# A change to a kernel

A Trainium2 kernel in raw Bass. Each change is traced through the code before it is run; then its result is given, and at the end why.

## The inputs

The reference program's inputs, by name, type and shape:

~~~text
x: float32 [128, 64, 128]
ctx_768: float32 [128, 64, 96]
g_xattn: float32 [2]
g_ffn: float32 [2]
L0_xattn_Wq: float32 [128, 512]
L0_xattn_Wk: float32 [96, 512]
L0_xattn_Wv: float32 [96, 512]
L0_xattn_Wo: float32 [512, 128]
L0_xattn_bo: float32 [128]
L0_ffn_gate_query: float32 [16, 128]
L0_ffn_log_temp: float32 []
L0_ffn_w1: float32 [16, 128, 512]
L0_ffn_b1: float32 [16, 512]
L0_ffn_w2: float32 [16, 512, 128]
L0_ffn_b2: float32 [16, 128]
L1_xattn_Wq: float32 [128, 1024]
L1_xattn_Wk: float32 [96, 1024]
L1_xattn_Wv: float32 [96, 1024]
L1_xattn_Wo: float32 [1024, 128]
L1_xattn_bo: float32 [128]
L1_ffn_Wr: float32 [128, 8]
L1_ffn_br: float32 [8]
L1_ffn_W1: float32 [8, 128, 128]
L1_ffn_b1: float32 [8, 128]
L1_ffn_W2: float32 [8, 128, 128]
L1_ffn_b2: float32 [8, 128]
~~~

## The kernel

This version passes the check below. Parts that the changes do not touch are left out, as marked.

~~~python
import itertools
from contextlib import ExitStack
import concourse.bass as bass
from concourse import mybir
F32 = mybir.dt.float32
F16 = mybir.dt.float16
U32 = mybir.dt.uint32
I32 = mybir.dt.int32
ALU = mybir.AluOpType
ACT = mybir.ActivationFunctionType
AX = mybir.AxisListType
P = 128
B, N, D, DC = 128, 64, 128, 96
NT = B * N // P
DH = 64
NE, CAP, DFF = 16, 32, 512
# ... lines 17 to 21 left out
class Step:
    def __init__(self, reg, mult, off):
        self.reg, self.mult, self.off = reg, mult, off
    def __add__(self, k):
        return Step(self.reg, self.mult, self.off + k)
    def __sub__(self, k):
        return self + (-k)
    def div(self, g):
        return Step(self.reg, self.mult // g, self.off // g)
    def mod(self, m):
        assert self.reg is None or self.mult % m == 0
        return self.off % m
    def inside(self, n):
        return True if self.reg is not None else 0 <= self.off < n
    def upto(self, n):
        return self if self.reg is not None or self.off <= n else Step(None, 0, n)
    def times(self, k, add=0):
        if self.reg is None:
            return self.off * k + add
        return self.reg * (self.mult * k) + (self.off * k + add)
    @property
    def value(self):
        return self.times(1)
# ... lines 45 to 47 left out
def wait(eng, sem, step, per=1, add=0):
    if isinstance(sem, Counter):
        sem, add = sem.handle, add + sem.start
    if step.reg is None and step.times(per, per + add) <= 0:
        return
    eng.wait_ge(sem, step.times(per, per + add))
def pipeline(eng, body, first, last, lo, hi, unroll):
# ... lines 55 to 57 left out
    for j in range(first, a):
        body(Step(None, 0, j))
    if n:
        with eng.Fori(0, n) as i:
            for u in range(unroll):
                body(Step(i, unroll, a + u))
    for j in range(b, last):
        body(Step(None, 0, j))
# ... lines 66 to 68 left out
def _build(nc, whole, I, out):
# ... lines 70 to 88 left out
    def load_all(eng, s, pairs):
        for to, frm in pairs:
            eng.dma_start(to, frm).then_inc(s, 16)
# ... lines 92 to 119 left out
    places = nc.dram_tensor("places", [B, NE * CAP], F16).ap()
# ... lines 121 to 150 left out
    def gates_scalar(e, s):
# ... lines 152 to 155 left out
        e.activation(half_g[:], tanh_g[:, 3:4], ACT.Copy, scale=1.0 / TOPK)
    def split(e_act, e_dve, s, k, raw, hi, lo):
        if e_act is not None:
            e_act.activation(hi, raw, ACT.Copy).then_inc(s["w_hi"], 1)
# ... lines 160 to 165 left out
    def matmul3(e, to, left, right, start=True, stop=True, **flags):
        three = products((left, right))
        for n, (a, b) in enumerate(three):
            last = e.matmul(to, a, b, start=start and n == 0, stop=stop and n == 2, **flags)
        return last
    NORM_STAGES = 6
    def queue_norm(e, s, lnt, part, tiles, stage=None):
# ... lines 173 to 190 left out
        for k in range(3):
            if stage in (None, 3 + k):
# ... lines 193 to 197 left out
                to = rstd[:, tiles] if k == 2 else y
                e.scalar_tensor_tensor(to, b, 1.5, y, ALU.add, ALU.mult).then_inc(s["v"], 1)
# ... lines 200 to 204 left out
    def fold_weights(s, G, raw, wqT, wkT, wvT, AT, Bw, psW, psA, psB):
# ... lines 206 to 236 left out
        def parts(g, hl):
            return [(psA[0:DC].rearrange("p h (k d) -> p h k d", d=D),
                     AT[:, hl, g].rearrange("p (k h) d -> p h k d", h=2)),
                    (psB[0:DC].rearrange("p h (k d) -> p h k d", d=D), Bw[:, hl, g])]
        def scalar(e):
            for g in range(G):
# ... lines 243 to 245 left out
                e.activation(wqT[:], psW[:, 0], ACT.Copy).then_inc(s["wT_scalar"], 1)
                e.activation(wkT[:], psW[:, 1, :, 0:DC], ACT.Copy).then_inc(s["wT_scalar"], 1)
                for n, (frm, to) in enumerate(parts(g, 0)):
                    e.wait_ge(s["fold"], 2 * g + n + 1)
                    e.activation(to, frm, ACT.Copy).then_inc(s["fold_hi"], 1)
        def vector(e, meanwhile):
            for g in range(G):
# ... lines 253 to 258 left out
                for n, ((frm, to), (_, hi)) in enumerate(zip(parts(g, 1), parts(g, 0))):
                    e.wait_ge(s["fold_hi"], 2 * g + n + 1)
                    e.tensor_tensor(to, frm, hi, ALU.subtract).then_inc(s["fold_lo"], 1)
        return tensor, scalar, vector
    def attention(tag, G, Wq, Wk, Wv, Wo, bo, gate, ew=None, rw=None):
# ... lines 264 to 267 left out
        with ExitStack() as c:
# ... lines 269 to 295 left out
            if first:
                with ExitStack() as cw:
# ... lines 298 to 312 left out
                    with nc.Block() as block:
                        @block.sync
                        def _(e):
# ... lines 316 to 320 left out
                            load_w1(e, Step(None, 0, 0))
                            load_x(e, 8, 16)
                            load_w2(e, Step(None, 0, 0))
# ... lines 324 to 349 left out
                        def _(e):
                            def tokens(e):
                                e.wait_ge(s["x0"], 16)
                                for t in range(8):
                                    queue_stats(e, Step(None, 0, t)).then_inc(s["stats"], 1)
# ... lines 355 to 414 left out
            with nc.Block() as block:
                @block.sync
                def _(e):
# ... lines 418 to 478 left out
                    for j in range(U + 2):
                        body(Step(None, 0, j))
# ... lines 481 to 487 left out
                def _(e):
                    def body(j):
# ... lines 490 to 500 left out
                        def keys(a, b):
                            wait(e, s[f"uc{b}"], a.key() - 1)
                            for h in range(4 * b, 4 * b + 4):
                                to = slice(P * (h % 4), P * (h % 4) + P)
                                for n, (al, cl) in enumerate(((0, 0), (0, 1), (1, 0))):
                                    for m in range(2):
                                        last = e.matmul(psU[half(m), b, to], AT[:, al, a.g, h, half(m)],
# ... lines 508 to 555 left out
                        if first and nx.on:
                            for hl in range(2):
                                for m in range(2):
                                    last = e.transpose(psC[half(m), hl, :], cc[:, nx.tp, hl, half(m)], ident16[:])
# ... lines 560 to 579 left out
                def _(e):
                    def body(j):
                        a, a1, a2, a3 = (Unit(j, k) for k in range(4))
                        def value_hi(a, b, name):
                            wait(e, s["V" + name], a.j)
                            wait(e, s["PV"], a.j - 2)
                            e.activation(vB[:, a.par, 0, b].rearrange("p k d -> p (k d)"), a.values(b),
                                         ACT.Copy).then_inc(s["vh" + name], 1)
                        nx = Unit(j, -1) if first else a
                        def tokens():
                            if nx.opens:
                                wait(e, s["X"], nx.t)
                                wait(e, s["S"], nx.j - G - 1)
                                e.activation(xT[:, nx.tp, :], psX, ACT.Copy).then_inc(s["xt"], 1)
                        if first and nx.on:
                            wait(e, s["C"], nx.t - 2)
                            e.activation(cc[:, nx.tp, 0, 0:DC], tile_of(nx.t, ctx32), ACT.Copy).then_inc(s["chi"], 1)
# ... lines 597 to 600 left out
                        def key_copy(b):
                            wait(e, s["S"], a.j - 2)
                            wait(e, s[f"U{b}"], a.key())
                            e.activation(u[:, a.slot, 4 * b:4 * b + 4].rearrange("p h l -> p (h l)"),
                                         psU[:, b, :], ACT.Copy).then_inc(s[f"uc{b}"], 1)
# ... lines 606 to 625 left out
                        if a2.on:
                            wait(e, s["mul"], a2.j)
                            wait(e, s[f"pt{a2.par}"], ring_of(a2.j, 2, a2.par) - 1, 16)
                            e.activation(Ph[:, a2.par, 0].rearrange("p k t -> p (k t)"),
                                         E[:, a2.four].rearrange("p h l -> p (h l)"), ACT.Copy)\
                             .then_inc(s["phi"], 1)
                        if first and nx.on:
# ... lines 633 to 635 left out
                            e.activation(cT[:, nx.ring], psC[0:DC], ACT.Copy).then_inc(s["ct"], 1)
# ... lines 637 to 646 left out
                def _(e):
                    def body(j):
# ... lines 649 to 657 left out
                        if first and a.on:
# ... lines 659 to 661 left out
                            hi, lo = (w[:, hl, bass.ds(n.value, 1), :].rearrange("p e f -> p (e f)") for hl in range(2))
# ... lines 663 to 688 left out
                def _(e):
# ... lines 690 to 729 left out
                    if first:
                        def span(lo, hi, ahead=()):
                            with e.Fori(0, (hi - lo) // 4) as i:
                                for u in range(4):
                                    body(Step(i, 4, lo + u), ahead)
                        e.wait_ge(s["x8"], 16)
                        for j in range(4):
                            body(Step(None, 0, j), (8 + j, 9 + j))
                        norm(1, slice(8, 16))
                        e.wait_ge(s["x16"], 16)
                        for j in range(4, 8):
                            body(Step(None, 0, j), range(3 * j, 3 * j + 4))
                        e.wait_ge(s["x32"], 64)
                        for part, lo in ((2, 8), (3, 24), (4, 40)):
                            if lo == 24:
                                e.wait_ge(s["x48"], 64)
                            for j in range(lo, lo + NORM_STAGES):
                                body(Step(None, 0, j), (24,) if j < 40 else ())
                                norm(part, slice(lo + 8, lo + 24), j - lo)
                            if lo < 40:
                                for j in range(lo + 6, lo + 8):
                                    body(Step(None, 0, j), (24,))
                                span(lo + 8, lo + 16, (24,))
                        span(46, U - 2)
                        for j in range(U - 2, U + 4):
                            body(Step(None, 0, j))
                    else:
                        for t in range(NT - 8, NT):
                            queue_stats(e, Step(None, 0, t)).then_inc(s["stats"], 1)
# ... lines 759 to 772 left out
    def expert_choice(tag, gate, ew):
        with ExitStack() as c:
            idx16 = sb(c, "idx16", [P, NE * CAP], F16)
# ... lines 776 to 779 left out
    def select_tokens(tag, ew, idx16, gate_slot, tok_slot):
        s = Sems(tag)
        temp = ew.temp
        with ExitStack() as c:
# ... lines 784 to 788 left out
            AB = sb(c, "ABs", [DC, 2, 2, 2, 8 * D], F16)
# ... lines 790 to 812 left out
            def keep_keys(e, q, bank):
# ... lines 814 to 817 left out
                e.activation(ust[:, n % UR, :, h, :], bank.rearrange("p (t k) -> p t k", k=P),
                             ACT.Copy).then_inc(s["kept"], 1)
            psZ = ps(c, "psZ", [P, NE, N], F32)
            with ExitStack() as cl:
# ... lines 822 to 831 left out
                HT = NT // 2
# ... lines 833 to 837 left out
                folded = [psF[0:DC].rearrange("p h (k d) -> p h k d", d=D)] \
                    + [AT[:, hl].rearrange("p (k h) d -> p h k d", h=2) for hl in range(2)]
                with nc.Block() as block:
# ... lines 841 to 854 left out
                    def _(e):
# ... lines 856 to 865 left out
                        def by_batch(hf):
                            e.wait_ge(s["l"], hf + 1)
                            for k in range(NE):
                                for side in range(2):
                                    rows = slice(64 * side, 64 * side + 64)
                                    to = slice(64 * side + HT * hf, 64 * side + HT * hf + HT)
                                    e.matmul(psZ[to, k, :], L[rows, hf, :, k], ident32[rows, rows], start=True, stop=True)
                        e.wait_ge(s["gqc"], 1)
                        e.transpose(psG, gqc[:], ident32[0:NE, 0:NE]).then_inc(s["gqT"], 1)
                        for j in range(STEPS):
                            par = j % 2
                            e.wait_ge(s["x_lo"], j + 1)
                            if j >= 2:
                                e.wait_ge(s["xT"], j - 1)
                            for hl in range(2):
                                for k in range(LT):
                                    last = e.transpose(psX[:, par, hl, k, :], xh[:, j % XR, hl, k, :], ident16[:])
# ... lines 883 to 917 left out
                    def _(e):
                        def hi(j):
                            if j >= XR:
                                e.wait_ge(s["X"], j - XR + 1)
                            e.activation(xh[:, j % XR, 0], x[:, LT * j:LT * j + LT, :], ACT.Copy).then_inc(s["x_hi"], 1)
                        hi(0)
                        e.wait_ge(s["gqT"], 1)
                        e.activation(gq[:, 0], psG, ACT.Copy).then_inc(s["gq_hi"], 1)
# ... lines 926 to 928 left out
                        for j in range(STEPS):
                            if j + XR < STEPS:
                                hi(j + XR)
                            if j == 2:
                                e.wait_ge(s["wF"], 1)
                                e.activation(wT[:, 0].rearrange("p k d -> p (k d)"), psF[:, 0], ACT.Copy)\
                                 .then_inc(s["wT"], 1)
                                e.activation(wT[:, 1, :, 0:DC], psF[:, 1].rearrange("p (k d) -> p k d", d=P)[:, :, 0:DC],
                                             ACT.Copy).then_inc(s["wT"], 1)
                            if j == 4:
                                e.wait_ge(s["fold"], 1)
                                e.activation(folded[1], folded[0], ACT.Copy).then_inc(s["fold_hi"], 1)
# ... lines 941 to 944 left out
                    def _(e):
                        for j in range(STEPS):
                            e.wait_ge(s["x_hi"], j + 1)
                            e.tensor_tensor(xh[:, j % XR, 1], x[:, LT * j:LT * j + LT, :], xh[:, j % XR, 0], ALU.subtract)\
                             .then_inc(s["x_lo"], 1)
# ... lines 950 to 991 left out
            ROUNDS = CAP // 8
# ... lines 993 to 995 left out
            i32 = sb(c, "i32", [P, NE, CAP], U32)
            vals = sb(c, "vals", [P, NE, CAP], F32)
            idx32 = sb(c, "idx32", [P, NE, CAP], F32)
# ... lines 999 to 1007 left out
            def folded(which, g, hl):
                to = AB[:, which, hl, g]
                return to.rearrange("p (k h d) -> p h k d", h=2, d=D) if which == 0 else \
                    to.rearrange("p (h k d) -> p h k d", h=2, d=D)
            with nc.Block() as block:
                @block.sync
                def _(e):
# ... lines 1015 to 1022 left out
                    for side in range(2):
                        for hl in range(2):
                            e.dma_start(by_side[1][side][:, hl], share16[64 * side:64 * side + 64, hl])\
                             .then_inc(s["shares"], 16)
                    e.wait_ge(s["idx16"], 1)
                    for side in range(2):
                        e.dma_start(by_side[0][side], idx16[64 * side:64 * side + 64, :]).then_inc(s["places"], 16)
# ... lines 1030 to 1053 left out
                def _(e):
                    def fold(k):
                        which, g = rest[k]
                        e.wait_ge(s["wF2"], k + 1)
                        if which == 0:
                            e.activation(wT[:, 0].rearrange("p k d -> p (k d)"), psF[:, 0], ACT.Copy)
                        e.activation(wT[:, 1, :, 0:DC], psF[:, 1].rearrange("p (k d) -> p k d", d=P)[:, :, 0:DC],
                                     ACT.Copy).then_inc(s["wT2"], 1)
                    def fold_hi(k):
                        e.wait_ge(s["fold2"], k + 1)
                        e.activation(folded(*rest[k], 0), psF[0:DC].rearrange("p h (k d) -> p h k d", d=D), ACT.Copy)\
                         .then_inc(s["fold_hi2"], 1)
                    def fold_lo(k):
                        e.wait_ge(s["fold_rest"], k + 1)
                        e.activation(folded(*rest[k], 1), psF[0:DC].rearrange("p h (k d) -> p h k d", d=D), ACT.Copy)\
# ... lines 1069 to 1090 left out
                def _(e):
                    done = itertools.count(1)
                    def tree_over_e(frm, op, to):
                        e.tensor_tensor(tree, frm[:, 0:8], frm[:, 8:16], op).then_inc(s["it"], 1)
                        e.wait_ge(s["it"], next(done))
                        e.tensor_tensor(tree[:, 0:4], tree[:, 0:4], tree[:, 4:8], op).then_inc(s["it"], 1)
                        e.wait_ge(s["it"], next(done))
                        e.tensor_tensor(tree[:, 0:2], tree[:, 0:2], tree[:, 2:4], op).then_inc(s["it"], 1)
                        e.wait_ge(s["it"], next(done))
                        e.tensor_tensor(to, tree[:, 0], tree[:, 1], op).then_inc(s["it"], 1)
                        e.wait_ge(s["it"], next(done))
                    def rows_to_one():
                        e.tensor_reduce(rmax[:, 1], lg[:], AX.X, ALU.add).then_inc(s["it"], 1)
# ... lines 1104 to 1107 left out
                        e.tensor_tensor(lg[:, halves[1]], lg[:, halves[1]], over_n(rmax[:, 1], 1), ALU.mult).then_inc(s["it"], 1)
                        e.wait_ge(s["it"], next(done))
                    e.tensor_copy(lg[:, halves[0]], psZ[:, halves[0]]).then_inc(s["it"], 1)
                    e.wait_ge(s["it"], next(done))
                    e.tensor_tensor(tree, lg[:, halves[0]], psZ[:, halves[1]], ALU.max).then_inc(s["it"], 1)
                    e.wait_ge(s["it"], next(done))
                    e.tensor_tensor(tree[:, 0:4], tree[:, 0:4], tree[:, 4:8], ALU.max).then_inc(s["it"], 1)
                    e.wait_ge(s["it"], next(done))
                    e.tensor_tensor(tree[:, 0:2], tree[:, 0:2], tree[:, 2:4], ALU.max).then_inc(s["it"], 1)
                    e.wait_ge(s["it"], next(done))
                    e.tensor_tensor(total[:], tree[:, 0], tree[:, 1], ALU.max).then_inc(s["it"], 1)
# ... lines 1119 to 1123 left out
                    e.tensor_reduce(rmax[:, 0], lg[:], AX.X, ALU.max).then_inc(s["it"], 1)
# ... lines 1125 to 1223 left out
    def run_experts(tag, gate, ew, idx16, gate_slot, tok_slot):
# ... lines 1225 to 1227 left out
        GB = 16
        GT = GB * N // P
        ROWS = GB * CAP
        RT = ROWS // P
        NG = B // GB
        with ExitStack() as c:
# ... lines 1234 to 1236 left out
            pick = sb(c, "pick", [P, 2, P], F16)
            rows16 = sb(c, "rows16", [P, NE * CAP], F16)
            EARLY = GT + 1
            sel = sb(c, "sel", [P, 2, NE * CAP], F16)
            xg = [shared[:].rearrange("p (l e c) -> p l e c", l=2, e=NE),
                  sb(c, "xg", [P, 2, NE, ROWS], F16)]
            g32 = sb(c, "g32", [P, FT, ROWS], F32)
            h = sb(c, "h", [P, 2, 2, FT, ROWS], F16)
            put = sb(c, "put", [P, RT, P], F16)
            lnt = sb(c, "lnte", [P, 4, NT], F32)
            eo32 = sb(c, "eo32", [P, RT, D], F32)
            eo = sb(c, "eo", [P, 2, RT, D], F16)
            psH = ps(c, "psH", [P, 4, 512], F32)
            psE = ps(c, "psE", [P, RT, D], F32)
            psA = ps(c, "psA", [P, 2, RT, D], F32)
            psR = ps(c, "psR", [P, 512], F32)
            with nc.Block() as block:
                @block.sync
                def _(e):
                    for n in seeded.values():
                        e.sem_inc(n.handle, n.start)
            def flat(G, per, off):
                return Step(None, 0, G * per + off)
            class At:
                def __init__(self, G, e):
                    self.G, self.e = G, e
                    self.par = e % 2
                    self.j = flat(G, NE, e)
                    self.k, self.bp = (e + 1) // 2, (e + 1) % 2
                    self.t = flat(G, GT, GT + self.k)
                def has(self, off):
                    return 0 <= NE * self.G + self.e + off < NE * NG
                def has_tile(self, off):
                    return GT * (self.G + 1) + self.k + off < NT
                def expert(self, off):
                    return (self.e + off) % NE
                def group(self, off):
                    return self.G + (self.e + off) // NE
                def rows(self, hl, off):
                    return xg[self.group(off) % 2][:, hl, self.expert(off), :]
            def gathered(parity, hl, batch):
                return xg[parity][:, hl, :, CAP * batch:CAP * batch + CAP]
            def rows_of(at):
                parity = (at.G + 1 + at.k // GT) % 2
                return [gathered(parity, at.bp, (at.k % GT) * 2 + side) for side in range(2)]
            def all_steps(eng, body):
                for e in (-1, 0):
                    body(At(0, e))
                for G in range(NG):
                    for e in range(1, NE + 1):
                        body(At(G, e))
            with nc.Block() as block:
                @block.sync
                def _(e):
                    def body(t):
                        wait(e, s["sel"], t - 1)
                        wait(e, s["rows"], t - EARLY - 1, 32)
                        for side in range(2):
                            e.dma_start(rows16[64 * side:64 * side + 64, :],
                                        places[bass.ds(t.times(2, side), 1)].broadcast_to([N, NE * CAP]))\
                             .then_inc(s["rows"], 16)
                    def load_shares(G):
                        wait(e, s["bias"], Step(None, 0, G - 1))
                        for q in range(2):
                            for k, hl in enumerate((0, 1, 0)):
                                rows = shares[hl, :, GB * G:GB * G + GB].rearrange("e (r q s) n -> q e r (s n)", q=2, s=2)
                                e.dma_start(weigh[64 * q + NE * k:64 * q + NE * k + NE], rows[q]).then_inc(s["weigh"], 16)
                    load_shares(0)
                    for k in range(EARLY, NT):
                        if k % GT == 3:
                            load_shares(k // GT)
                        body(Step(None, 0, k))
                    wait(e, s["H"], flat(NG - 2, NE, NE - 1), FT)
                    load_all(e, s["next"], [(AB1[:, 0].rearrange("p l g k -> p (l g k)"), folds[0].rearrange("p l g k -> p (l g k)")),
                                            (AB1[:, 1].rearrange("p l g k -> p (l g k)"), folds[1].rearrange("p l g k -> p (l g k)")),
                                            (cT1[:, 0].rearrange("p h t -> p (h t)"), context_T[0]),
                                            (u1[:, 1].rearrange("p h l -> p (h l)"), keys_ahead[0])])
                    e.wait_ge(s["next"], 64)
                @block.tensor
                def _(e):
                    def batch_rows(par):
                        e.matmul(psR[:], pick[:, par, :], idx16[:], start=True, stop=True).then_inc(s["R"], 1)
                    def take(par, hl, banks):
                        for side, to in enumerate(banks):
                            q = slice(64 * side, 64 * side + 64)
# ... lines 1322 to 1339 stand in the diff
                        if a.has_tile(0):
                            if a.bp == 0:
                                wait(e, s["sel"], a.t)
                                wait(e, s["x_hi"], a.t)
                            else:
                                wait(e, s["x_lo"], a.t)
                                wait(e, s["g_0"], a.t, 2, -1)
                            wait(e, s["gelu"], j, FT)
                            take(tpar, a.bp, (psR[:], psH[:, 3, :]))
                        if a.has(1):
                            if a.e % NE == NE - 1:
                                t = a.t - 1
                                wait(e, s["g_0"], t, 2)
                                wait(e, s["g_1"], t, 2)
                            for ft in range(FT):
                                wait(e, s["gelu"], j, FT, ft + 1 - FT)
                                if ft == 3:
                                    if a.has_tile(0):
                                        wait(e, s["g_1"], a.t, 2, a.bp - 1)
                                    else:
                                        wait(e, s["g_1"], Step(None, 0, NT - 1), 2)
                                last = matmul3(e, psH[:, ft, :],
                                               [w1[:, hl, a.expert(1), ft * P:ft * P + P] for hl in range(2)],
                                               [a.rows(hl, 1) for hl in range(2)])
                                last.then_inc(s["H"], 1)
                        if a.has(0):
                            wait(e, s["h_lo"], j, 2)
                            wait(e, s["gated"], j - 1)
                        for r in range(RT):
                            if a.has(0):
                                for ft in range(FT):
                                    last = matmul3(e, psE[:, r, :],
                                                   [h[:, par, hl, ft, r * P:r * P + P] for hl in range(2)],
                                                   [w2[:, hl, a.expert(0), ft, :] for hl in range(2)],
                                                   r == ft == 0, ft == FT - 1, skip_group_check=True)
                        if a.has(0):
                            last.then_inc(s["E"], 1)
                        if a.has(-1):
                            wait(e, s["put"], j - 1, RT)
                            wait(e, s["eo_lo"], j - 1)
                            if a.e == 1:
                                wait(e, seeded["xadd"], flat(a.G, 1, -1))
                                wait(e, s["weigh"], flat(a.G, 1, 0), 96)
                                for r in range(RT):
                                    for bp in range(2):
                                        rows = slice(64 * bp, 64 * bp + 3 * NE)
                                        last = e.matmul(psA[:, bp, r, :], weigh[rows, r, :], b2[rows], start=r == 0, stop=False, skip_group_check=True)
                                last.then_inc(s["bias"], 1)
                            for r in range(RT):
                                for hl in range(2):
                                    for bp in range(2):
                                        rows = slice(64 * bp, 64 * bp + 64)
                                        last = e.matmul(psA[:, bp, r, :], put[rows, r, :], eo[rows, hl, r, :],
                                                        start=False,
                                                        stop=a.e == NE and hl == 1, skip_group_check=True)
                            last.then_inc(s["A"], 1)
# ... lines 1396 to 1416 stand in the diff
                            wait(e, s["g"], a.t, 2, a.bp - 1)
                            e.activation(rows_of(a)[1], psH[:, 3, :].rearrange("p (e c) -> p e c", c=CAP), ACT.Copy)\
                             .then_inc(s["g_1"], 1)
                        for ft in range(FT):
                            if ft == 2 and a.bp == 1 and a.has_tile(1):
                                tpar = (a.k + 1) % 2
                                wait(e, s["ln"], a.t + 1)
                                wait(e, s["g"], a.t - 1, 2)
                                e.activation(xn[:, tpar, 0], xnf[:, tpar], ACT.Copy).then_inc(s["x_hi"], 1)
                            if ft == 2 and a.has(-1):
                                wait(e, s["gated"], j - 1)
                                wait(e, seeded["A"], j - 2)
                                e.activation(eo[:, 0], eo32[:], ACT.Copy).then_inc(s["eo_hi"], 1)
                            if a.has(1):
                                wait(e, s["H"], j + 1, FT, ft + 1 - FT)
                                if ft % 2 == 0:
                                    wait(e, s["h_lo"], j, 2, ft // 2 - 1)
                                e.activation(g32[:, ft, :], psH[:, ft, :], ACT.Gelu_apprx_tanh,
                                             bias=b1T[:, a.expert(1) * FT + ft:a.expert(1) * FT + ft + 1]).then_inc(s["gelu"], 1)
                                if ft % 2 == 1:
                                    wait(e, s["gelu"], j + 1, FT, ft + 1 - FT)
                                    wait(e, s["E"], j - 1)
                                    e.activation(h[:, 1 - par, 0, ft - 1:ft + 1, :], g32[:, ft - 1:ft + 1, :],
                                                 ACT.Copy).then_inc(s["h_hi"], 1)
                    all_steps(e, body)
                @block.vector
                def _(e):
                    def queue_pick(t, par):
                        wait(e, s["R"], t - 2)
                        e.tensor_copy(pick[:, par].rearrange("p (b n) -> p b n", n=N),
                                      ident16[:].rearrange("p (q t) -> p q t", q=2)[:, :, bass.ds(t.value, 1)]
                                      .broadcast_to([P, 2, N])).then_inc(s["pick"], 1)
                    def queue_tile(t, par):
                        wait(e, s["x_lo"], t - 2)
                        e.tensor_scalar(xnf[:, par], tile_of(t, x), column_of(t, mean), column_of(t, rstd),
                                        ALU.subtract, ALU.mult).then_inc(s["ln"], 1)
                    def split_tile(t, par):
                        wait(e, s["x_hi"], t)
                        e.tensor_tensor(xn[:, par, 1], xnf[:, par], xn[:, par, 0], ALU.subtract)\
                         .then_inc(s["x_lo"], 1)
                    def select(t, par, early):
                        if early:
                            wait(e, s["R"], t)
                        else:
                            wait(e, s["rows"], t - EARLY, 32)
                        wait(e, s["g"], t - 2, 2)
                        e.tensor_scalar(sel[:, par, :], psR[:] if early else rows16[:], token_of_p[:], None,
                                        ALU.is_equal).then_inc(s["sel"], 1)
# ... lines 1465 to 1480 stand in the diff
                        def h_low(q):
                            if a.has(1):
                                wait(e, s["h_hi"], j + 1, 2, q - 1)
                                wait(e, s["E"], j - 1)
                                e.tensor_tensor(h[:, 1 - par, 1, 2 * q:2 * q + 2, :], g32[:, 2 * q:2 * q + 2, :],
                                                h[:, 1 - par, 0, 2 * q:2 * q + 2, :], ALU.subtract)\
                                 .then_inc(s["h_lo"], 1)
                        if a.has_tile(0):
                            gathered_rows(a.t, a.bp, rows_of(a)[0], psR[:])
                        if a.has(-1):
                            wait(e, s["E"], j - 1)
                            wait(e, s["eo_lo"], j - 2)
                            g4 = gate_slot[:, a.expert(-1), a.group(-1) * RT:a.group(-1) * RT + RT]
                            e.tensor_tensor(eo32[:], psE[:], g4.unsqueeze(2).broadcast_to([P, RT, D]),
                                            ALU.mult).then_inc(s["gated"], 1)
                        if next_tile:
                            queue_tile(a.t + 1, (a.k + 1) % 2)
                        if a.e == 1 and a.G > 0:
                            residual(a.G, -1)
                        if a.has(-1):
                            wait(e, seeded["A"], j - 2)
                            for r in range(RT):
                                e.tensor_scalar(put[:, r, :], iota[:],
                                                tok_slot[:, a.expert(-1), a.group(-1) * RT + r:a.group(-1) * RT + r + 1],
                                                None, ALU.is_equal).then_inc(s["put"], 1)
                        h_low(0)
                        if a.has(-1):
                            wait(e, s["eo_hi"], j - 1)
                            e.tensor_tensor(eo[:, 1], eo32[:], eo[:, 0], ALU.subtract)\
                             .then_inc(s["eo_lo"], 1)
                        if next_tile:
                            select(a.t + 1, (a.k + 1) % 2, False)
                        h_low(1)
                        if next_tile:
                            split_tile(a.t + 1, (a.k + 1) % 2)
                        if a.G == NG - 1 and 4 <= a.e < 4 + 2 * NORM_STAGES and a.e % 2 == 0:
                            stage = (a.e - 4) // 2
                            queue_norm(e, s, lnt, 0, ready1, stage)
                            if stage == NORM_STAGES - 1:
                                queue_shift(e, s, 0, ready1, nmr1)
                        if a.G > 0:
                            if a.e == 2:
                                group_stats(a.G, -1, (0, 1))
                            elif 3 <= a.e <= 14 and a.e % 2 == 1:
                                group_stats(a.G, -1, (2 + (a.e - 3) // 2,))
                    def residual(G, off):
                        wait(e, seeded["A"], flat(G, NE, NE * off + NE - 1))
                        for q in range(2):
                            xs = x[:].rearrange("p (t h) d -> p t h d", h=2)\
                                [:, bass.ds(flat(G, RT, RT * off).value, RT), q, :]
                            last = e.scalar_tensor_tensor(xs, psA[:, q], gate, xs, ALU.mult, ALU.add)
                        last.then_inc(s["xadd"], 1)
                    def group_stats(G, off, tiles):
                        wait(e, seeded["xadd"], flat(G, 1, off))
                        for k in tiles:
                            queue_stats(e, flat(G, GT, GT * off + k))
                    all_steps(e, body)
                    residual(NG - 1, 0)
        s.close()
    class RoutedWeights:
        def __init__(self, c):
            self.s = Sems("rw")
            self.w = sb(c, "rw", [P, NE1, 2, D], F32)
            self.wr = sb(c, "rwr", [P, NE1], F32)
            self.br = sb(c, "rbr", [P, NE1], F32)
            self.bias = sb(c, "rbias", [64, TOPK + 1, D], F32)
        def clear(self, e):
            e.memset(self.bias[:], 0.0).then_inc(self.s["clear"], 1)
        def load_small(self, e, n):
            if n == 0:
                e.wait_ge(self.s["clear"], 1)
                load_all(e, self.s["small"], [(self.wr[:], I["L1_ffn_Wr"])])
            elif n == 1:
                load_all(e, self.s["small"], [(self.br[:], I["L1_ffn_br"].partition_broadcast(P))])
            else:
                half, k, layer = (n - 2) // 4, (n - 2) // 2 % 2, (n - 2) % 2
                r = 32 * half + NE1 * k
                to = self.bias[r:r + NE1, TOPK if layer else k]
                frm = I[f"L1_ffn_b{layer + 1}"]
                load_all(e, self.s["small"], [(to, frm)])
# ... lines 1561 to 1566 left out
    def routed(tag, rw, so):
        s = Sems(tag)
        TS = 2
# ... lines 1570 to 1573 left out
        with ExitStack() as c:
# ... lines 1575 to 1601 left out
            psH = ps(c, "psHr", [P, 2, TS, TOPK * D], F32)
# ... lines 1603 to 1612 left out
            with nc.Block() as block:
                @block.sync
                def _(e):
                    def store(lo, hi):
                        e.dma_start(ov[:, bass.ds(lo.value, hi), :], x[:, bass.ds(lo.value, hi), :]).then_inc(so, 16)
                    def body(j):
# ... lines 1619 to 1623 left out
                        if slot == 1 and (j - 9).inside(STEPS):
                            wait(e, s["res"], j - 6)
                            store(Step((j - 9).reg, (j - 9).mult * TS, (j - 9).off * TS), 4 * TS)
# ... lines 1627 to 1631 left out
                    for lo, hi in zip(edges, edges[1:]):
                        e.wait_ge(s["res"], hi // TS)
                        store(Step(None, 0, lo), hi - lo)
# ... lines 1635 to 1664 left out
                def _(e):
                    def body(j):
# ... lines 1667 to 1681 left out
                        if now:
# ... lines 1683 to 1685 left out
                            for t in range(TS):
                                for bp in range(2):
                                    e.matmul(psH[64 * bp:64 * bp + 64, par, t, :], of_b[:, j.mod(4), 2 * t + bp, :],
# ... lines 1689 to 1693 left out
                            for t in range(TS):
                                for k in range(TOPK):
                                    for bp in range(2):
                                        b = 2 * t + bp
                                        last = e.matmul(psH[64 * bp:64 * bp + 64, par, t, k * D:k * D + D],
# ... lines 1699 to 1719 left out
                    body(Step(None, 0, -1))
# ... lines 1721 to 1735 left out
                def _(e):
                    e.dma_start(x0[1::2, :], x[64:65, :, :]).then_inc(s["x0"], 16)
                    def body(j):
                        if (j + 1).inside(STEPS):
# ... lines 1740 to 1742 left out
                            e.activation(xT[:, par, :], psX[:, par, 0:TS * P], ACT.Copy).then_inc(s["xT"], 1)
                            wait(e, s["O"], j - 3)
                            e.activation(of_b[0:64, (j + 1).mod(4)],
                                         chosen[:, bass.ds((j + 1).times(2 * TS), 2 * TS)].unsqueeze(2)
                                         .broadcast_to([64, 2 * TS, N]), ACT.Copy).then_inc(s["of_b"], 1)
                        if j.inside(STEPS):
# ... lines 1749 to 1751 left out
                            e.activation(g[:, par].rearrange("p k d -> p (k d)"),
                                         psH[:, par].rearrange("p t f -> p (t f)"), ACT.Gelu, bias=zero_col[:])                             .then_inc(s["gelu"], 1)
# ... lines 1754 to 1762 left out
                    e.activation(erow[:], psA[0:1, 0:B * TOPK].rearrange("o (s k) -> o s k", k=BK), ACT.Copy)\
# ... lines 1764 to 1767 left out
                def _(e):
                    def body(j):
                        if (j + 2).inside(STEPS):
                            par = (j + 2).mod(2)
                            wait(e, s["X"], j)
                            for k in range(TS):
                                t = Step((j + 2).reg, (j + 2).mult * TS, (j + 2).off * TS + k)
# ... lines 1775 to 1800 left out
                    body(Step(None, 0, -2))
# ... lines 1802 to 1832 left out
                    body(Step(None, 0, -1))
# ... lines 1834 to 1865 left out
~~~

## The check

Each version is built for the chip and then run in the instruction-level simulator with its race detector on. The run must end, and the outputs must be finite and agree with the reference within bounds. A version can fail by a data race, a semaphore race, a deadlock, NaN or inf, wrong values, a read of memory that it has not written, or a refusal by the build. The simulator fills memory that was never written with NaN and refuses most reads of bytes that still belong to an earlier tile.

## Change 1, to the kernel above

~~~diff
--- before.py
+++ after.py
@@ -1322,18 +1322,19 @@
                             last = e.matmul(to, xn[q, par, hl, :], sel[q, par, :],
                                             start=True, stop=True)
                         last.then_inc(s["g"], 1)
-                    for k in range(GT + 1):
+                    wait(e, s["pick"], Step(None, 0, 0))
+                    batch_rows(0)
+                    for k in range(GT):
                         t = Step(None, 0, k)
-                        wait(e, s["pick"], t)
-                        wait(e, s["sel"], t - 1)
-                        batch_rows(k % 2)
-                        if k < GT:
-                            wait(e, s["sel"], t)
-                            wait(e, s["x_lo"], t)
-                            wait(e, s["g_0"], t - 1, 2)
-                            wait(e, s["g_1"], t - 1, 2)
-                            for hl in range(2):
-                                take(k % 2, hl, (psH[:, 2 * hl, :], psH[:, 2 * hl + 1, :]))
+                        wait(e, s["pick"], t + 1)
+                        wait(e, s["sel"], t)
+                        batch_rows((k + 1) % 2)
+                        wait(e, s["x_lo"], t)
+                        for hl in range(2):
+                            wait(e, s["g_1"], t - 1, 2, hl - 1)
+                            if hl:
+                                wait(e, s["g_0"], t - 1, 2)
+                            take(k % 2, hl, (psH[:, 2 * hl, :], psH[:, 2 * hl + 1, :]))
                     def body(a):
                         j, par = a.j, a.par
                         tpar = a.k % 2
@@ -1396,21 +1397,22 @@
                     all_steps(e, body)
                 @block.scalar
                 def _(e):
-                    for k in range(GT + 1):
+                    def high(k):
                         t = Step(None, 0, k)
                         wait(e, s["ln"], t)
                         wait(e, s["g"], t - 2, 2)
                         e.activation(xn[:, k % 2, 0], xnf[:, k % 2], ACT.Copy).then_inc(s["x_hi"], 1)
-                        if k < GT:
-                            for hl in range(2):
-                                wait(e, s["g"], t, 2, hl - 1)
-                                if hl == 0:
-                                    e.activation(gathered(0, hl, 2 * k),
-                                                 psH[:, 2 * hl, :].rearrange("p (e c) -> p e c", c=CAP), ACT.Copy)\
-                                     .then_inc(s["g_0"], 1)
-                                e.activation(gathered(0, hl, 2 * k + 1),
-                                             psH[:, 2 * hl + 1, :].rearrange("p (e c) -> p e c", c=CAP), ACT.Copy)\
-                                 .then_inc(s["g_1"], 1)
+                    def first_rows(k, hl, side):
+                        wait(e, s["g"], Step(None, 0, k), 2, hl - 1)
+                        e.activation(gathered(0, hl, 2 * k + side),
+                                     psH[:, 2 * hl + side, :].rearrange("p (e c) -> p e c", c=CAP), ACT.Copy)\
+                         .then_inc(s[f"g_{side}"], 1)
+                    high(0)
+                    for k in range(GT):
+                        high(k + 1)
+                        first_rows(k, 0, 0)
+                        first_rows(k, 0, 1)
+                        first_rows(k, 1, 1)
                     def body(a):
                         j, par = a.j, a.par
                         if a.has_tile(0):
@@ -1465,16 +1467,20 @@
                     def gathered_rows(t, hl, to, frm):
                         wait(e, s["g"], t, 2, hl - 1)
                         e.tensor_copy(to, frm.rearrange("p (e c) -> p e c", c=CAP)).then_inc(s["g_0"], 1)
-                    queue_pick(Step(None, 0, 0), 0)
-                    queue_tile(Step(None, 0, 0), 0)
-                    for k in range(EARLY):
-                        t = Step(None, 0, k)
-                        split_tile(t, k % 2)
-                        select(t, k % 2, True)
-                        if k < GT:
-                            queue_pick(t + 1, 1 - k % 2)
-                            queue_tile(t + 1, 1 - k % 2)
-                            gathered_rows(t, 1, gathered(0, 1, 2 * k), psH[:, 2, :])
+                    def first_pick(k):
+                        queue_pick(Step(None, 0, k), k % 2)
+                        queue_tile(Step(None, 0, k), k % 2)
+                    def first_select(k):
+                        split_tile(Step(None, 0, k), k % 2)
+                        select(Step(None, 0, k), k % 2, True)
+                    first_pick(0)
+                    first_select(0)
+                    first_pick(1)
+                    for k in range(GT):
+                        first_select(k + 1)
+                        if k + 2 <= GT:
+                            first_pick(k + 2)
+                        gathered_rows(Step(None, 0, k), 1, gathered(0, 1, 2 * k), psH[:, 2, :])
                     def body(a):
                         j, par = a.j, a.par
                         next_tile = a.bp == 1 and a.has_tile(1)
~~~

### Trace

**Step 1. The diff, hunk by hunk.**
- Tensor hunk: `batch_rows(0)` is peeled, and trip k issues `batch_rows((k + 1) % 2)` before its takes. The waits on `g_0` and `g_1` are split per hl. It touches `psR`, `psH` banks 0 to 3, and `pick`, `sel`, `x_lo`, `g`, `R`.
- Scalar hunk: `high(k + 1)` now stands before the copies of tile k. It touches `xn`, `xnf`, `psH` banks 0, 1, 3, and `x_hi`, `g_0`, `g_1`.
- Vector hunk: `first_select(k + 1)` and `first_pick(k + 2)` now stand before `gathered_rows(k)`. It touches `pick`, `xnf`, `xn`, `sel`, `psR`, `psH` bank 2 and `g_0`.

**Step 2. Numbers.** GB = 16 gives GT = 8, EARLY = 9, FT = 4. `wait(e, sem, step, per, add)` waits for off·per + per + add. Each take adds 1 to `g`, so take(k, hl) brings it to 2k + 1 + hl. `psH` has four 2 KiB banks. Shapes and dtypes are unchanged, so no operand rule comes into question.

**Step 3. Can the start deadlock?** Vector issues pick 0, tile 0 (`ln` = 1), then `split_tile(0)`, which waits for `x_hi` >= 1. `high(0)` supplies it. `select(0)` needs `R` >= 1, supplied by the peeled `batch_rows(0)`. Pick 1 and tile 1 have no positive wait. Tensor at k = 0 needs `pick` >= 2 and `sel` >= 1, both supplied, and issues R = 2. Vector's `first_select(1)` needs `x_hi` >= 2 and `R` >= 2. `high(1)` needs `ln` >= 2. All are supplied.

A middle trip, k = 3: tensor needs `pick` >= 5, `sel` >= 4, `x_lo` >= 4. Vector's trip 2 gives pick 4 and select 3. `first_pick(4)` needs `R` >= 3, and R has reached 4 by tensor's trip 2. Last trip, k = 7: `pick` >= 9 comes from `first_pick(8)` in vector's trip 6. `first_select(8)` needs R = 9 from tensor's trip 7. No cycle appears.

**Step 4. `psR`, `xn` and `sel` reuse.** Before `batch_rows` for tile k + 1, `sel` >= k + 1 means that select(k) has finished reading `psR`. `high(k + 1)` overwrites parity (k + 1) % 2, last used by tile k − 1, and waits for `g` >= 2k, the end of take(k − 1, 1). `select(k + 1)` waits for the same value. `queue_tile(k + 2)` waits for `x_lo` >= k + 1, so `xnf` of tile k is split. `queue_pick(k + 2)` waits for `R` >= k + 1. These close.

**Step 5. Banks 0 and 1 in take(k, 0).** The wait is `g_1` >= 2k − 1. Trip k − 1 raises `g_1` at `first_rows(k-1, 0, 1)` and again at `first_rows(k-1, 1, 1)`. Value 2k − 1 means bank 1 has been read. Bank 0 was read by the scalar instruction just before it. The Trainium skill's PSUM page calls the ScalarE queue strict FIFO, and the reads go through that one engine in turn. No fault is claimed there.

**Step 6. Bank 2 in take(k, 1).** Its reader is `gathered_rows(k-1)` on vector, which adds to `g_0`. Scalar's `first_rows(k-1, 0, 0)` adds to the same semaphore. Tensor waits `g_0` >= 2k, meant as k from each engine. Can scalar supply one too many?

Take k = 1. Tensor has no `g_0` wait before take(1, 0), only `pick` >= 3, `sel` >= 2, `x_lo` >= 2 and `g_1` >= 1. On vector, `first_select(1)` and `first_pick(2)` come before `gathered_rows(0)`, so none of these implies that copy. take(1, 0) raises `g` to 3. Scalar then needs for `high(2)`: `ln` >= 3, from `queue_tile(2)`, again before `gathered_rows(0)`, and `g` >= 2. Next `first_rows(1, 0, 0)` needs `g` >= 3 and adds to `g_0`.

So `g_0` can be 2 from scalar tiles 0 and 1 with vector at 0, or from scalar tile 0 and vector tile 0. The wait `g_0` >= 2 accepts either. Nothing makes `first_rows(1, 0, 0)` follow tensor's wait. In the old order both takes stood behind `g_0` >= 2k, so scalar could not run ahead.

The consequence is that take(1, 1) may write bank 2 while `gathered_rows(0)` reads it. The added `g_1` >= 2k wait speaks only of scalar copies. Trips 2 to 7 repeat the pattern; at k = 7, 14 can be 8 from scalar plus 6 from vector.

**Step 7. Bank 3 in take(k, 1).** `g_1` >= 2k means that `first_rows(k-1, 1, 1)` is complete. This closes inside the loop.

**Step 8. Entry to `body`.** The first call is At(0, -1): bp = 0, t = 8. Tensor waits `sel` >= 9 and `x_hi` >= 9. The `gelu` wait for j = −1 is not positive. It then takes into `psR` and `psH[:, 3, :]`.

Bank 3 still holds tile 7's hl = 1 rows for `first_rows(7, 1, 1)`. Formerly the ninth `x_hi` followed that copy in scalar's program. Now `high(8)` stands before all of tile 7's copies, and `select(8)` says nothing of scalar's copies of tile 7. No wait for `g_1` = 16 lies before this take. This is an unordered PSUM write against a read, and a bank conflict. Three scalar copies are still outstanding there, so an actual overlap or overwrite is likely.

**Step 9. Vector's end.** `gathered_rows(7)` reads bank 2 after `g` >= 16. The next writer of bank 2 is the expert matmul at e = 0's predecessor, reached after `g_0` >= 2t + 2 = 16 only where `a.e % NE == NE - 1`, and e = −1 satisfies that with t = 7. Both producers total 16 there, so this bank closes.

**Step 10. Weighing.** Two faults stand. The `g_0` wait that different increments can meet arises at k = 1 on every run of the code, as an ordering fault. The unguarded bank 3 take comes later, after k = 7. A detector that tracks only data accesses would name a race instead. The earlier fault is in the semaphore, so the forecast is a failure reported as a semaphore race on `g_0`, with the PSUM data race as the alternative.

Verdict before the run: it fails with a semaphore race (chance of passing: 4 in 100).

### Result

The version failed with a semaphore race.

~~~text
SemaphoreRace: Activation (I-19699) increments semaphore 113:me_g_0 from 2 to 3 and is not ordered after PE (I-8085)'s wait for it >= 2, which can be met by DVE (I-22592) (incremented it to 2) and also by this update: on hardware the wait may pass after either.
~~~

## Trying a fix

Step 6 found this: at k = 1 PE's wait is `g_0` >= 2, DVE's update is `gathered_rows(0)`, and Activation's 2-to-3 update is `first_rows(1, 0, 0)`, released by take(1, 0). Step 8's missing wait before tile 8's take is mended too.

~~~diff
--- before.py
+++ after.py
@@ -1331,9 +1331,9 @@
                         batch_rows((k + 1) % 2)
                         wait(e, s["x_lo"], t)
+                        wait(e, s["g_0"], t - 1, 2)
                         for hl in range(2):
                             wait(e, s["g_1"], t - 1, 2, hl - 1)
-                            if hl:
-                                wait(e, s["g_0"], t - 1, 2)
                             take(k % 2, hl, (psH[:, 2 * hl, :], psH[:, 2 * hl + 1, :]))
+                    wait(e, s["g_1"], Step(None, 0, GT - 1), 2)
                     def body(a):
                         j, par = a.j, a.par
~~~

Before take(k, 0), `g_0` can total only 2k, so both engines have finished tile k - 1, and tile k's updates follow the wait. `gathered_rows(k-1)` needs R = k + 1 and `high(k)`, both supplied in trip k - 1, so no cycle arises. After the loop `g_1` >= 16 covers all scalar copies, including bank 3 and the last scalar `g_0` update, before tile 8. Left-out lines remain a small risk. Chance of passing: 91 in 100.

The patched version passed the check.

The pass confirms that the two waits together satisfy the check; neither was tested alone, and the patched version was not run on a chip. They cure the fault but add more order than needed: take(k, 0) writes banks 0 and 1, yet waits for `gathered_rows(k-1)` on bank 2. That overlap is given up. "both engines have finished tile k - 1" is false: scalar's `g_1` copies may be outstanding, and the `g_1` waits guard them.

## Why change 1 failed

The rule that decides the case is in the message: where two engines feed one semaphore, an increment that a wait does not count must not be able to stand in for one that it does. It is safe when ordered after the wait, or after the increments counted.

The passing kernel shared the semaphore too, but waited `g_0` >= 2k before either take of tile k, so scalar's next increment always came after that wait.

A chip can be harmed: take(1, 1) may write bank 2 while vector reads it, which the Trainium skill's PSUM page calls a collision with wrong data. That interleaving was not run.

The trace in hindsight. The forecast was right, by the right cause. Step 6 decided it, with the semaphore, value and producers.

Step 8's bank 3 fault was not reported by the run. By the code it stands, and the patched version closes it with `wait(e, s["g_1"], Step(None, 0, GT - 1), 2)`, which is 16, before `body`. The words "Three scalar copies are still outstanding there" are too strong: `first_rows(7, 0, 0)` and `first_rows(7, 0, 1)` need only `g` >= 15 and may be done, so up to three can be outstanding.

Step 9's "Both producers total 16 there" is false: vector's `gathered_rows` at e = -1 can bring its own count to 9, which with 7 from scalar also makes 16. Bank 2 still closes, since scalar supplies at most 8, but in the failing version that wait has the same kind of semaphore race. The patched version's wait for `g_1` >= 16 puts scalar's eighth `g_0` increment before the take that releases vector's ninth.

To carry over. When a wait on a semaphore fed by two engines is moved behind an instruction that lets one of them continue, count whether that engine's next increment can replace the other's missing one. When a producer's increment moves ahead of its copies, recheck the later waits that relied on it to imply those copies.
